# A change to a kernel

A Trainium2 kernel in Tile. Each change is traced through the code before it is run; then its result is given, and at the end why.

## The kernel

This version passes the check below. Parts that the changes do not touch are left out, as marked.

~~~python
import math
from contextlib import ExitStack
import concourse.bass as bass
import concourse.tile as tile
from concourse import mybir
from concourse.masks import make_identity
from concourse._compat import with_exitstack
F32 = mybir.dt.float32
AF = mybir.ActivationFunctionType
ALU = mybir.AluOpType
AX = mybir.AxisListType
PSUM = bass.MemoryType.PSUM
DRAM = bass.MemoryType.DRAM
P = 128
NEG = -1e30
BIG = 3.0e38
def bcast(ap, axis, n):
    ap = ap.unsqueeze(axis)
    shape = list(ap.shape)
    shape[axis] = n
    return ap.broadcast_to(shape)
@with_exitstack
def general_kernel(
# ... lines 24 to 36 left out
    wbT: bass.AP,
# ... lines 38 to 43 left out
    w_outT: bass.AP,
    b_out: bass.AP,
    out: bass.AP,
):
    nc = tc.nc
    S, I, C = x.shape
    CZ = z.shape[2]
    H = wbT.shape[1]
    D0 = C // H
    H1, D1, BAND = 4, 64, 16
    G = 32
    GE = C // G
    NB = I // P
    KC = C // P
# ... lines 58 to 62 left out
    const = ctx.enter_context(tc.tile_pool(name="const", bufs=1))
# ... lines 64 to 66 left out
    ones = const.tile([P, P], F32, name="ones")
    nc.vector.memset(ones, 1.0)
# ... lines 69 to 80 left out
    def load_row(src, name):
        n = src.shape[0]
        t = const.tile([P, n], F32, name=name)
        nc.sync.dma_start(t, src.unsqueeze(0).broadcast_to([P, n]))
# ... lines 85 to 107 left out
    def gn_finish(st, nj, pool, psum, tag):
# ... lines 109 to 113 left out
        ps = psum.tile([P, 512], F32, name=f"gps_{tag}", tag="mm")
# ... lines 115 to 121 left out
        ps2 = psum.tile([P, 512], F32, name=f"gps2_{tag}", tag="mm")
# ... lines 123 to 128 left out
        for dst, src in ((M, mu), (R, rs)):
# ... lines 130 to 137 left out
    GA = min(16, S)
# ... lines 139 to 145 left out
    w_out = load_chunks(w_outT, C, "w_out")
    wb = const.tile([CZ, H], F32, name="wb")
    nc.sync.dma_start(wb, wbT)
# ... lines 149 to 156 left out
    bout_r = load_row(b_out, "bout_r")
# ... lines 158 to 163 left out
    with tc.tile_pool(name="pre", bufs=2) as pre, tc.tile_pool(
        name="pre1", bufs=1
    ) as pre1, tc.tile_pool(name="pre_ps", bufs=2, space=PSUM) as pps:
        lnb_w = pre1.tile([P, KC, P], F32, name="lnb_w")
        for k in range(KC):
            nc.vector.tensor_scalar_mul(lnb_w[:, k, :], ones, lnb_c[:, k : k + 1])
        for w, dst in ((wq, qb), (wk, kb)):
            for m in range(KC):
                ps = pps.tile([P, 512], F32, name="b_ps", tag="mm")
# ... lines 173 to 179 left out
        ps = pps.tile([P, 512], F32, name="b_ps", tag="mm")
# ... lines 181 to 184 left out
        nc.vector.tensor_scalar_mul(lzb_w, ones, lzb_c)
        ps = pps.tile([P, 512], F32, name="b_ps", tag="mm")
        nc.tensor.matmul(ps[:, :H], lzb_w, wb, start=True, stop=True)
# ... lines 188 to 193 left out
        nc.vector.tensor_scalar_mul(wb, wb, lzw_c)
# ... lines 195 to 197 left out
        nga = S // GA
        st0 = pre1.tile([P, G, nga, 6], F32, name="st0")
        JB = 32
        zjobs = [(b, j) for b in range(NB) for j in range(0, I, JB)]
        def z_front(b, j0):
            zt = pre.tile([P, JB, CZ], F32, name="zt", tag="zt", bufs=3)
            nc.sync.dma_start(zt, z[b * P : (b + 1) * P, j0 : j0 + JB, :])
            st = pre.tile([P, JB, 6], F32, name="zst", tag="zst")
            for j in range(JB):
                nc.vector.bn_stats(st[:, j, :], zt[:, j, :])
            mu = pre.tile([P, JB], F32, name="zmu", tag="zmu")
            df = pre.tile([P, JB], F32, name="zdf", tag="zdf")
            var = pre.tile([P, JB], F32, name="zvar", tag="zvar")
            nc.vector.tensor_add(mu, st[:, :, 1], st[:, :, 4])
            nc.vector.tensor_scalar_mul(mu, mu, 0.5)
            nc.vector.tensor_sub(df, st[:, :, 1], st[:, :, 4])
            nc.vector.scalar_tensor_tensor(df, df, 0.25, df, ALU.mult, ALU.mult)
            nc.vector.tensor_add(var, st[:, :, 2], st[:, :, 5])
            nc.vector.scalar_tensor_tensor(var, var, 1.0 / CZ, df, ALU.mult, ALU.add)
            nc.vector.tensor_scalar_add(var, var, 1e-5)
            nc.gpsimd.tensor_tensor(zt, zt, bcast(mu, 2, CZ), ALU.subtract)
            rs = pre.tile([P, JB], F32, name="zrs", tag="zrs")
            nt = pre.tile([P, JB], F32, name="znt", tag="znt")
            nc.scalar.activation(rs, var, AF.Sqrt)
            nc.vector.reciprocal(rs, rs)
            nc.vector.tensor_mul(nt, rs, rs)
            nc.vector.tensor_mul(nt, nt, var)
            nc.vector.tensor_scalar(nt, nt, -0.5, 1.5, ALU.mult, ALU.add)
            nc.vector.tensor_mul(rs, rs, nt)
            return zt, rs
        def z_back(b, j0, zt, rs):
            ps_b = pps.tile([P, JB, H], F32, name="ps_b", tag="bias")
            def project(q, zT):
                for a in range(4):
                    nc.tensor.matmul(ps_b[:, q * 4 + a, :], zT[:, a, :], wb, start=True, stop=True)
            last = None
            for q in range(JB // 4):
                ps_t = pps.tile([P, 512], F32, name="ps_t", tag="zT", bufs=3)
                for a in range(4):
                    nc.tensor.transpose(ps_t[:, a * P : (a + 1) * P], zt[:, q * 4 + a, :], ident)
# ... lines 238 to 248 left out
        per = -(-len(zjobs) // nga)
        behind = None
        for j in range(nga):
# ... lines 252 to 254 left out
            for job in zjobs[j * per : (j + 1) * per]:
                front = z_front(*job)
                if behind is not None:
                    z_back(*behind)
                behind = (*job, *front)
        z_back(*behind)
        M0, R0 = gn_finish(st0, nga, pre1, pps, "l0")
# ... lines 262 to 270 left out
    ) as ps_s, tc.tile_pool(name="ps_t", bufs=2, space=PSUM) as ps_t, tc.tile_pool(
        name="ps_o", bufs=1, space=PSUM
    ) as ps_o:
        def mm(name):
            return ps_mm.tile([P, 512], F32, name=name, tag="mm")
        def prep(p, d):
# ... lines 277 to 280 left out
            nc.sync.dma_start(mj, mask[s0 : s0 + 2, :].unsqueeze(0).broadcast_to([P, 2, I]))
# ... lines 282 to 285 left out
            yield
# ... lines 287 to 295 left out
            yield
# ... lines 297 to 301 left out
            yield
            xgT = sb.tile([P, KC, N2], F32, name="xgT", tag="xgT", bufs=1)
            xnT = sb.tile([P, KC, N2], F32, name="xnT", tag="xnT")
            for dst, src in ((xgT, xg), (xnT, xn)):
                for k in range(KC):
                    ps = mm("ps_x")
# ... lines 308 to 310 left out
                    yield
# ... lines 312 to 314 left out
            for w, src, dst, kind in ((wq, xnT, qT, 0), (wk, xnT, kT, 1), (wg, xgT, gT, 2)):
                for m in range(KC):
                    ps = mm("ps_p")
# ... lines 318 to 327 left out
                    yield
            v = sb.tile([P, 2, NB, C], F32, name="v", tag="v")
            for r in range(2):
                ps = mm("ps_v")
# ... lines 332 to 341 left out
                yield
# ... lines 343 to 350 left out
            yield
# ... lines 352 to 359 left out
        def scores(d, r, hs, row):
# ... lines 361 to 363 left out
            for b in range(NB):
                for h in hs:
                    c, q = divmod(h, P // D0)
                    rs = slice(q * D0, (q + 1) * D0)
# ... lines 368 to 410 left out
        def finish_row(d, r, row, xo):
# ... lines 412 to 416 left out
            ps = mm("ps_r")
# ... lines 418 to 430 left out
            ps = mm("ps_y")
# ... lines 432 to 441 left out
        for _ in prep(0, d):
            pass
        xo = None
        for p in range(NP):
# ... lines 446 to 450 left out
            def drain1():
                r_, h_, e_ = pend1.pop(0)
                pend2.append((r_, h_, values(h_, e_)))
            def drain2():
                r_, h_, eT_ = pend2.pop(0)
# ... lines 456 to 463 left out
            for r, h in work:
                if h == 0:
                    rws.append(
# ... lines 467 to 476 left out
                next(ahead, None)
# ... lines 478 to 485 left out
            for _ in ahead:
# ... lines 487 to 513 left out
    ) as ps_s, tc.tile_pool(name="ps1_t", bufs=2, space=PSUM) as ps_t, tc.tile_pool(
        name="ps1_o", bufs=1, space=PSUM
    ) as ps_o:
        def mm1(name):
            return ps_mm.tile([P, 512], F32, name=name, tag="mm")
        def prep1(p, d):
# ... lines 520 to 524 left out
            nc.gpsimd.tensor_tensor(xt, xt, bcast(bout_r, 1, 2 * NB), ALU.add)
            d["xb"] = xt
            yield
            xgT = sb.tile([P, KC, N2], F32, name="xgT1", tag="xgT")
            for k in range(KC):
                ps = mm1("ps_x1")
# ... lines 531 to 533 left out
                yield
            qT = sb.tile([P, KC, N2], F32, name="qT1", tag="qT")
            kT = sb.tile([P, KC, N2], F32, name="kT1", tag="kT")
            for n, dst in ((0, qT), (1, kT)):
                for m in range(KC):
                    ps = mm1("ps_p1")
# ... lines 540 to 547 left out
                    yield
            v = sb.tile([P, 2, NB, C], F32, name="v1", tag="v")
            vm = sb.tile([KM, 2, C], F32, name="vm1", tag="vm")
            for r in range(2):
                ps = mm1("ps_v1")
# ... lines 553 to 562 left out
                yield
            ps = mm1("ps_vm")
# ... lines 565 to 574 left out
            yield
        def scores1(d, r, c):
# ... lines 577 to 583 left out
            pss = [ps_s.tile([P, 512], F32, name="ps_sc1", tag="s") for _ in range(2)]
            for q0, nq, k0, nk, at in wins:
                for q in range(2):
                    rs = slice(q * D1, (q + 1) * D1)
# ... lines 588 to 635 left out
        def apply1(d, r, c, o, eT, emT):
            for q in range(2):
                hs = slice((2 * c + q) * D1, (2 * c + q + 1) * D1)
# ... lines 639 to 643 left out
        def finish1(d, r, o, yo):
            oT = sb.tile([P, KC, I], F32, name="oT1", tag="oT")
            nc.vector.tensor_copy(oT, o)
            ps = mm1("ps_y1")
            for b in range(NB):
                for k in range(KC):
                    nc.tensor.matmul(
                        ps[:, b * C : (b + 1) * C], oT[:, k, b * P : (b + 1) * P], w_out[:, k, :],
# ... lines 652 to 658 left out
        for _ in prep1(0, d):
            pass
        for p in range(NP):
# ... lines 662 to 665 left out
            def step1():
                r_, c_, e_ = pend1.pop(0)
                pend2.append((r_, c_, values1(*e_)))
            def step2():
                r_, c_, eT_ = pend2.pop(0)
# ... lines 671 to 675 left out
            for r in range(2):
                for c in range(KC):
                    pend1.append((r, c, scores1(d, r, c)))
                    for _ in range(3):
                        next(ahead, None)
# ... lines 681 to 688 left out
            for _ in ahead:
                pass
            nc.sync.dma_start(rows(out, 2 * p, 2), yo)
            d = nxt
@with_exitstack
def fast_kernel(
    ctx: ExitStack,
    tc: tile.TileContext,
    x: bass.AP,
    z: bass.AP,
    mask: bass.AP,
    maskT: bass.AP,
    ln_m_w: bass.AP,
    ln_m_b: bass.AP,
    ln_z_w: bass.AP,
    ln_z_b: bass.AP,
    wqT: bass.AP,
    wkT: bass.AP,
    wvT: bass.AP,
    wbT: bass.AP,
    wgT: bass.AP,
    bg: bass.AP,
    woT: bass.AP,
    bo: bass.AP,
    w_inT: bass.AP,
    b_in: bass.AP,
    w_outT: bass.AP,
    b_out: bass.AP,
    out: bass.AP,
    verdict: bass.AP,
):
    nc = tc.nc
    S, I, C = x.shape
    CZ = z.shape[2]
    H = wbT.shape[1]
    D0 = C // H
    H1, D1, BAND = 4, 64, 16
    G = 32
    GE = C // G
    NB = I // P
    KC = C // P
    NP = S // 2
    N2 = 2 * I
    assert (I, C, CZ, H, D0, NB, KC) == (256, 256, 128, 8, 32, 2, 2)
    QS = 1.0 / math.sqrt(D0)
    QS1 = 1.0 / math.sqrt(D1)
    const = ctx.enter_context(tc.tile_pool(name="const", bufs=1))
    dram = ctx.enter_context(tc.tile_pool(name="dram", bufs=1, space=DRAM))
    ident = const.tile([P, P], F32, name="ident")
    make_identity(nc, ident)
    ones = const.tile([P, P], F32, name="ones")
    nc.vector.memset(ones, 1.0)
    avg = const.tile([P, P], F32, name="avg")
# ... lines 742 to 759 stand in the diff
            nc.vector.bn_stats(st[:, g, j, :], src_tile[:, :, g * GE : (g + 1) * GE])
    def gn_merge(src_tile, n, run, j, pool):
        if j == 0:
            gn_stats(src_tile, n, run, 0)
            return
        st = pool.tile([P, G, 1, 6], F32, name="gst", tag="gst", bufs=2)
        d = pool.tile([P, G, 2], F32, name="gd", tag="gd", bufs=2)
        d2 = pool.tile([P, G, 2], F32, name="gd2", tag="gd2", bufs=2)
        gn_stats(src_tile, n, st, 0)
        new = st.rearrange("p g a (h f) -> p g (a h) f", f=3)
        old = run.rearrange("p g a (h f) -> p g (a h) f", f=3)
        each = n * GE / 2
        nc.vector.tensor_sub(d, new[:, :, :, 1], old[:, :, :, 1])
        nc.vector.scalar_tensor_tensor(d2, d, each * j / (j + 1), d, ALU.mult, ALU.mult)
        nc.vector.tensor_add(d2, d2, new[:, :, :, 2])
        nc.vector.tensor_add(old[:, :, :, 2], old[:, :, :, 2], d2)
        nc.vector.scalar_tensor_tensor(
            old[:, :, :, 1], d, 1.0 / (j + 1), old[:, :, :, 1], ALU.mult, ALU.add
        )
        nc.vector.tensor_add(old[:, :, :, 0], old[:, :, :, 0], new[:, :, :, 0])
    def gn_finish(st, nj, pool, psum, tag):
        mv = pool.tile([P, G, 2], F32, name=f"mv_{tag}", tag="gn_mv")
        for g in range(G):
            nc.vector.bn_aggr(mv[:, g, :], st[:, g, :, :].rearrange("p a b -> p (a b)"))
        mean_p = pool.tile([P, G], F32, name=f"mean_{tag}", tag="gn_a")
        nc.vector.tensor_copy(mean_p, mv[:, :, 0])
        ps = psum.tile([P, 512], F32, name=f"gps_{tag}", tag="mm")
        nc.tensor.matmul(ps[:, :G], avg, mean_p, start=True, stop=True)
        mu = pool.tile([P, G], F32, name=f"mu_{tag}", tag="gn_b")
        nc.vector.tensor_copy(mu, ps[:, :G])
        d = pool.tile([P, G], F32, name=f"d_{tag}", tag="gn_c")
        nc.vector.tensor_sub(d, mean_p, mu)
        nc.vector.tensor_mul(d, d, d)
        nc.vector.tensor_add(d, d, mv[:, :, 1])
        ps2 = psum.tile([P, 512], F32, name=f"gps2_{tag}", tag="mm")
        nc.tensor.matmul(ps2[:, :G], avg, d, start=True, stop=True)
        rs = pool.tile([P, G], F32, name=f"rs_{tag}", tag="gn_d")
        nc.vector.tensor_scalar_add(rs, ps2[:, :G], 1e-5)
        nc.gpsimd.tensor_tensor(rs, rs, mhalf[:, :G], ALU.pow)
        M = const.tile([P, C], F32, name=f"M_{tag}")
        R = const.tile([P, C], F32, name=f"R_{tag}")
        for dst, src in ((M, mu), (R, rs)):
            nc.vector.tensor_copy(dst.rearrange("p (g e) -> p g e", e=GE), bcast(src, 2, GE))
        return M, R
    def gn_apply(dst, src, M, R):
        n = src.shape[1]
        nc.gpsimd.tensor_tensor(dst, src, bcast(M, 1, n), ALU.subtract)
        nc.gpsimd.tensor_tensor(dst, dst, bcast(R, 1, n), ALU.mult)
    def rows(ap, s0, n):
        return ap[s0 : s0 + n].rearrange("s (b p) c -> p (s b) c", p=P)
    GA = min(16, S)
    eb = const.tile([P, H, NB, I], F32, name="eb")
    lnb_c = load_col(ln_m_b, "lnb_c")
    wq = load_chunks(wqT, C, "wq")
# ... lines 814 to 820 stand in the diff
    wg = load_chunks(wgT, C, "wg")
    wo = load_chunks(woT, C, "wo")
    w_in = load_chunks(w_inT, 3 * C, "w_in")
    w_out = const.tile([P, KC, C], F32, name="w_out")
# ... lines 825 to 841 stand in the diff
    vb_r = const.tile([P, C], F32, name="vb_r")
    bz_r = const.tile([P, H], F32, name="bz_r")
    ok = const.tile([P, 32], F32, name="ok")
    done = []
    def check(src, lo, hi, pool):
        n = src.shape[1]
        a = pool.tile([P, 512], F32, name="chk", tag="chk", bufs=1)[:, :n]
        nc.vector.tensor_scalar(a, src, lo, None, ALU.is_gt)
        nc.vector.scalar_tensor_tensor(a, src, hi, a, ALU.is_lt, ALU.mult)
        nc.vector.tensor_reduce(ok[:, len(done) : len(done) + 1], a, AX.X, ALU.min)
        done.append(src)
    def group_pairs(src, g):
        return src[:, :, g * GE : (g + 2) * GE].rearrange("p n (h e) -> p n e h", h=2)
    def moments_steps(run, n, pool, psum, tag):
        ps = psum.tile([P, 512], F32, name=f"gps_{tag}", tag="mm")
        mean_p = pool.tile([P, G], F32, name=f"mean_{tag}", tag="gn_a", bufs=1)
        nc.vector.tensor_copy(mean_p, run[:, :, 1])
        nc.tensor.matmul(ps[:, :G], avg, mean_p, start=True, stop=True)
        yield
        mu = pool.tile([P, G], F32, name=f"mu_{tag}", tag="gn_b", bufs=1)
        nc.vector.tensor_copy(mu, ps[:, :G])
        d = pool.tile([P, G], F32, name=f"d_{tag}", tag="gn_c", bufs=1)
        nc.vector.tensor_sub(d, mean_p, mu)
        nc.vector.tensor_mul(d, d, d)
        nc.vector.scalar_tensor_tensor(d, run[:, :, 2], 1.0 / n, d, ALU.mult, ALU.add)
        ps2 = psum.tile([P, 512], F32, name=f"gps2_{tag}", tag="mm")
        nc.tensor.matmul(ps2[:, :G], avg, d, start=True, stop=True)
        yield
        rs = pool.tile([P, G], F32, name=f"rs_{tag}", tag="gn_d", bufs=1)
        nc.vector.tensor_scalar_add(rs, ps2[:, :G], 1e-5)
        nc.gpsimd.tensor_tensor(rs, rs, mhalf[:, :G], ALU.pow)
        yield
        M = const.tile([P, C], F32, name=f"M_{tag}")
        R = const.tile([P, C], F32, name=f"R_{tag}")
        for dst, src in ((M, mu), (R, rs)):
            nc.vector.tensor_copy(dst.rearrange("p (g e) -> p g e", e=GE), bcast(src, 2, GE))
        yield M, R
    pz = tc.alloc_tile_pool(name="pre_z", bufs=1, side="right")
    px = tc.alloc_tile_pool(name="pre_x", bufs=1, side="left")
    ps_mm = tc.alloc_tile_pool(name="ps_mm", bufs=2, space=PSUM)
    pps = tc.alloc_tile_pool(name="pre_ps", bufs=2, space=PSUM)
    def mm(name):
        return ps_mm.tile([P, 512], F32, name=name, tag="mm")
    def weights():
        lnb_w = pz.tile([P, KC, P], F32, name="lnb_w")
        for k in range(KC):
            nc.vector.tensor_scalar_mul(lnb_w[:, k, :], ones, lnb_c[:, k : k + 1])
        for w, dst in ((wq, qb), (wk, kb)):
            pss = []
            for m in range(KC):
                ps = mm("b_ps")
                for k in range(KC):
                    nc.tensor.matmul(
                        ps[:, 0:1], w[:, k, m * P : (m + 1) * P], lnb_c[:, k : k + 1],
                        start=(k == 0), stop=(k == KC - 1),
                    )
                pss.append(ps)
            yield
            for m in range(KC):
                nc.vector.tensor_copy(dst[:, m : m + 1], pss[m][:, 0:1])
        nc.vector.tensor_scalar_mul(qb, qb, QS)
        ps_v = mm("b_ps")
        for k in range(KC):
            nc.tensor.matmul(ps_v[:, :C], lnb_w[:, k, :], wv[:, k, :], start=(k == 0), stop=(k == KC - 1))
        lzb_w = pz.tile([P, P], F32, name="lzb_w")
        nc.vector.tensor_scalar_mul(lzb_w, ones, lzb_c)
        ps_z = mm("b_ps")
        nc.tensor.matmul(ps_z[:, :H], lzb_w, wb, start=True, stop=True)
        yield
        nc.vector.tensor_copy(vb_r, ps_v[:, :C])
        nc.vector.tensor_copy(bz_r, ps_z[:, :H])
        for k in range(KC):
            nc.vector.tensor_scalar(wq[:, k, :], wq[:, k, :], lnw_c[:, k : k + 1], QS, ALU.mult, ALU.mult)
            nc.vector.tensor_scalar_mul(wk[:, k, :], wk[:, k, :], lnw_c[:, k : k + 1])
            nc.vector.tensor_scalar_mul(wv[:, k, :], wv[:, k, :], lnw_c[:, k : k + 1])
        nc.vector.tensor_scalar_mul(wb, wb, lzw_c)
        for ws in ((wq, wk), (wv,)):
            pss = []
            for w in ws:
                ps = mm("b_ps")
                for k in range(KC):
                    nc.tensor.matmul(ps[:, :C], avg, w[:, k, :], start=(k == 0), stop=(k == KC - 1))
                pss.append(ps)
            if ws == (wv,):
                ps_b = mm("b_ps")
                nc.tensor.matmul(ps_b[:, :H], avg, wb, start=True, stop=True)
            yield
            for w, ps in zip(ws, pss):
                for k in range(KC):
                    nc.vector.scalar_tensor_tensor(w[:, k, :], ps[:, :C], -1.0 / KC, w[:, k, :], ALU.mult, ALU.add)
        nc.vector.tensor_sub(wb, wb, ps_b[:, :H])
        nc.vector.memset(wbz, 0.0)
        for j in range(4):
            nc.vector.tensor_copy(wbz[:, j, j, :], wb)
        yield
        for k in range(KC):
            nc.vector.tensor_scalar_mul(w_in[:, k, 0:C], w_in[:, k, 0:C], QS1)
# ... lines 939 to 960 stand in the diff
                mark(i // (IB // 4))
            nc.vector.bn_stats(
                st[:, i : i + 2, :].rearrange("p i f -> p (i f)"),
                zt[:, i : i + 2, :].rearrange("p i c -> p c i"),
            )
        at = i0 % IS
        if at == 0:
            zrs = pz.tile([P, IS], F32, name="zrs", tag="zrs", bufs=3)
        rs = zrs[:, at : at + IB]
        nc.vector.tensor_scalar(rs, st[:, :, 2], 1.0 / CZ, 1e-5, ALU.mult, ALU.add)
        nc.gpsimd.tensor_tensor(rs, rs, mhalf[:, :IB], ALU.pow)
        return zt, zrs
    def z_back(b, i0, zt, rs):
        nonlocal turned
        at = i0 % IS
        for j in range(at // 16, (at + IB) // 16):
            zTs = []
            for g in range(4):
                ps_t = pps.tile([P, 512], F32, name="ps_t", tag="zT", bufs=3)
                i = (4 * j + g) * 4 - at
                for a in range(4):
                    nc.tensor.transpose(ps_t[:, a * P : (a + 1) * P], zt[:, i + a, :], ident)
                zT = pz.tile([P, 512], F32, name="zT", tag="zT", bufs=10)
                nc.scalar.copy(zT, ps_t)
                zTs.append(zT)
            z_project()
            turned = (b, i0 - at, rs, j, zTs)
    def z_project():
        nonlocal turned, ps_b
        if turned is None:
            return
        (b, i0, rs, j, zTs), turned = turned, None
        if j == 0:
            ps_b = pps.tile([P, 512], F32, name="ps_b", tag="bias", bufs=1)
        for g in range(4):
            nc.tensor.matmul(
                ps_b[32 * g : 32 * (g + 1), :], wbz[:, j].rearrange("p a h -> p (a h)"), zTs[g],
                start=(j == 0), stop=(j == 3),
            )
        if j == 1:
            z_exp()
        if j < 3:
            return
        bT = pz.tile([P, 512], F32, name="bT", tag="bT", bufs=2)
        nc.scalar.copy(bT, ps_b)
        ps_k = pps.tile([P, 4, 4, 4, H], F32, name="ps_k", tag="keys", bufs=1)
        for a in range(4):
            nc.tensor.transpose(
                ps_k[:, a].rearrange("p g j h -> p (g j h)"), bT[:, a * P : (a + 1) * P], ident
            )
        bt = pz.tile([P, IS, H], F32, name="bt", tag="bt", bufs=2)
        for j in range(4):
            q = slice(j * 16, (j + 1) * 16)
            nc.vector.tensor_tensor(
                bt[:, q, :].rearrange("p (g a) h -> p g a h", g=4), ps_k[:, :, :, j, :].rearrange("p a g h -> p g a h"),
                bcast(rs[:, q].rearrange("p (g a) -> p g a", g=4), 3, H), ALU.mult,
            )
        weighed.append((b, i0, bt))
    def z_exp():
        while weighed:
            b, i0, bt = weighed.pop()
            for h in range(H):
                nc.scalar.activation(
                    eb[:, h, :, b * P + i0 // NB : b * P + (i0 + IS) // NB],
                    bt[:, :, h].rearrange("p (u b) -> p b u", b=NB), AF.Exp, bias=bz_r[:, h : h + 1],
                )
    def x_block(j):
# ... lines 1028 to 1035 stand in the diff
        run = pz.tile([P, G, 3], F32, name="run0")
        d = pz.tile([P, nga, G], F32, name="run0_d")
        nc.vector.tensor_reduce(run[:, :, 1], st0[:, :, :, 1].rearrange("p j g -> p g j"), AX.X, ALU.add)
        nc.vector.tensor_scalar_mul(run[:, :, 1], run[:, :, 1], 1.0 / nga)
        nc.vector.tensor_tensor(d, st0[:, :, :, 1], bcast(run[:, :, 1], 1, nga), ALU.subtract)
        nc.vector.scalar_tensor_tensor(d, d, float(each), d, ALU.mult, ALU.mult)
        nc.vector.tensor_tensor(d, d, st0[:, :, :, 2], ALU.add)
        nc.vector.tensor_reduce(run[:, :, 2], d.rearrange("p j g -> p g j"), AX.X, ALU.add)
        return moments_steps(run, nga * each, pz, ps_mm, "l0")
    GB = min(8, S)
    HQ = P // D0
    NT = 2 * NB
    x1 = [dram.tile([GB, I, C], F32, name=f"x1_{j}") for j in range(S // GB)]
    rs_d = [dram.tile([NT * P], F32, name=f"rs_d{p}") for p in range(NP)]
    rsum = dram.tile([NP, HQ, 2, KC, I], F32, name="rsum")
    st1 = const.tile([P, G, 3], F32, name="st1")
    RC = 2 * KC
    pick = const.tile([P, RC, RC, D0 // RC], F32, name="pick")
    nc.vector.memset(pick, 0.0)
    for n in range(RC):
        nc.vector.memset(pick[:, n, n, :], 1.0)
    class Pair:
        def __init__(self, p):
            self.p = p
            self.oT = {}
            self.xt = la.tile([P, NT, C], F32, name="xt", tag="xt", bufs=5)
            nc.sync.dma_start(
                self.xt.rearrange("p (s b) c -> p s (b c)", b=NB),
                x[2 * p : 2 * p + 2].rearrange("s (p b) c -> p s (b c)", b=NB),
            )
        def centre(self):
            self.xg = la.tile([P, NT, C], F32, name="xg", tag="xg", bufs=2)
            nc.gpsimd.tensor_tensor(self.xg, self.xt, bcast(M0, 1, NT), ALU.subtract)
        def scale(self):
            nc.gpsimd.tensor_tensor(self.xg, self.xg, bcast(R0, 1, NT), ALU.mult)
        def residual(self):
            nc.gpsimd.tensor_tensor(self.xt, self.xt, bcast(bo_r, 1, NT), ALU.add)
        def moments(self, r):
            if r == 0:
                self.st = la.tile([P, NT, 6], F32, name="lst", tag="lst", bufs=2)
                self.mv = la.tile([P, NT, 2], F32, name="lmv", tag="lmv", bufs=2)
            for t in range(r * NB, (r + 1) * NB):
                nc.vector.bn_stats(self.st[:, t, :], self.xg[:, t, :])
            if r == 0:
                return
            for t in range(NT):
                nc.vector.bn_aggr(self.mv[:, t, :], self.st[:, t, :])
            self.rs = la.tile([P, NT], F32, name="lrs", tag="lrs", bufs=2)
            nc.vector.tensor_scalar_add(self.rs, self.mv[:, :, 1], 1e-5)
        def root(self):
            nc.gpsimd.tensor_tensor(self.rs, self.rs, mhalf[:, :NT], ALU.pow)
        def send(self, queue=nc.sync):
            queue.dma_start(rs_d[self.p].rearrange("(t p) -> p t", p=P), self.rs)
        def fetch(self, queue=nc.sync):
            self.rs_r = la.tile([P, NT * P], F32, name="rs_r", tag="rs_r", bufs=2)
            queue.dma_start(self.rs_r, rs_d[self.p].unsqueeze(0).broadcast_to([P, NT * P]))
# ... lines 1092 to 1107 left out
        def project(self, which, m):
# ... lines 1109 to 1116 left out
            ps = mm("ps_p")
# ... lines 1118 to 1125 left out
        def values(self, r):
            if r == 0:
                self.v = la.tile([P, 2, NB, C], F32, name="v", tag="v", bufs=2)
            self.ps_v = mm("ps_v")
# ... lines 1130 to 1141 left out
        def scores(self, r, c):
            self.pss = [ps_s.tile([P, 2, NB, I], F32, name="ps_sc", tag="s") for _ in range(2)]
            for b in range(NB):
                for q in range(HQ):
                    rs = slice(q * D0, (q + 1) * D0)
# ... lines 1147 to 1155 left out
        def add_bias(self, r, c, pss):
            es = []
            for a in range(2):
# ... lines 1159 to 1161 left out
                es.append(e)
            eb2 = []
            for a in range(2):
                t = lb.tile([P, 2, I], F32, name="eboth", tag=f"eboth{a}", bufs=2)
                nc.gpsimd.tensor_tensor(t, es[a][:, :, 0, :], es[a][:, :, 1, :], ALU.add)
                eb2.append(t)
# ... lines 1168 to 1189 left out
        def invert(self):
# ... lines 1191 to 1196 left out
            for q in range(HQ):
                nc.sync.dma_start(
                    self.rvb[q * D0 : (q + 1) * D0].rearrange("p r c i -> p (r c i)"),
                    rsum[self.p, q].rearrange("r c i -> (r c i)").unsqueeze(0).broadcast_to([D0, RC * I]),
# ... lines 1201 to 1203 left out
        def out_row(self, r):
            nonlocal xo
# ... lines 1206 to 1208 left out
            self.ps_y = mm("ps_y")
# ... lines 1210 to 1229 left out
    def moments_of(src, j):
        new = st1 if j == 0 else lb.tile([P, G, 3], F32, name="gst", tag="gst", bufs=2)
        for g in range(0, G, 2):
            later.append(lambda g=g: nc.vector.bn_stats(
# ... lines 1234 to 1240 left out
            nc.vector.tensor_sub(d, new[:, :, 1], st1[:, :, 1])
            nc.vector.scalar_tensor_tensor(d2, d, each * j / (j + 1), d, ALU.mult, ALU.mult)
            nc.vector.tensor_add(d2, d2, new[:, :, 2])
            nc.vector.tensor_add(st1[:, :, 2], st1[:, :, 2], d2)
            nc.vector.scalar_tensor_tensor(
                st1[:, :, 1], d, 1.0 / (j + 1), st1[:, :, 1], ALU.mult, ALU.add
            )
        later.append(merge)
    def some(n):
        for _ in range(min(n, len(later))):
            later.pop(0)()
    def nothing(*_):
        pass
    class Nobody:
        def __getattr__(self, name):
            return nothing
    def pair(p):
        return Pair(p) if p < NP else Nobody()
    turned, weighed = None, []
    zrs = ps_b = la = lb = ps_s = ps_o = M0 = R0 = None
    now = nxt = nn = None
    steps = None
    def begin():
        nonlocal steps
        steps = x_moments()
        next(steps)
    def take():
        nonlocal la, now
        px.release()
        la = tc.alloc_tile_pool(name="l0_early", bufs=1, side="left", reuse_waits="tile")
        now = pair(0)
    def norm():
        nonlocal M0, R0, nxt
        M0, R0 = next(steps)
        now.centre()
        now.scale()
        nxt = pair(1)
    def weigh():
        nonlocal nn
        now.moments(0)
        now.moments(1)
        now.root()
        nn = pair(2)
    plan = {
        (0, 4): begin, (1, 1): lambda: next(steps), (1, 3): lambda: next(steps), (1, 4): take, (2, 3): norm,
        (3, 4): weigh,
        (5, 3): lambda: now.send(nc.scalar),
        (6, 4): lambda: now.turn([mm("ps_x") for _ in range(KC)]),
        (7, 2): lambda: now.fetch(nc.scalar),
        (7, 4): lambda: now.normal(),
# ... lines 1291 to 1309 stand in the diff
                    ended = n
            mark(4)
        assert not plan
        z_back(*behind)
        z_project()
        z_exp()
        now.project("qT", 0)
        now.project("kT", 0)
        for f in ("centre", "scale"):
            getattr(nxt, f)()
        for r in range(2):
            nxt.moments(r)
    pps.release()
    pz.release()
    lb = tc.alloc_tile_pool(name="l0_late", bufs=1, side="right", reuse_waits="tile")
    ps_s = tc.alloc_tile_pool(name="ps_s", bufs=2, space=PSUM, reuse_waits="tile")
    ps_o = tc.alloc_tile_pool(name="ps_o", bufs=1, space=PSUM, reuse_waits="tile")
    ov = ps_o.tile([P, I], F32, name="ps_ov")
    su = ps_o.tile([P, I], F32, name="ps_su")
    with tc.manual_schedule():
        old = was = Nobody()
        es = nn3 = None
        for p in range(NP):
            nxt.root()
            nxt.send()
            ps = now.scores(0, 0)
            e = now.add_bias(0, 0, ps)
            was.apply(1, 1, es)
            was.gate(1, 1)
            was.invert()
            nxt.fetch()
            nn.centre()
            if p == 0:
                nxt.residual()
            now.project("qT", 1)
            now.project("kT", 1)
            some(1)
            now.values(0)
            now.keep_values(0)
            es = e
            ps = now.scores(0, 1)
            e = now.add_bias(0, 1, ps)
            nn.scale()
            if p == 0:
                now.residual()
            now.apply(0, 0, es)
            now.project("gT", 0)
            now.gate(0, 0)
            old.out_row(1)
            some(1)
# ... lines 1360 to 1373 left out
            es = e
            ps = now.scores(1, 1)
            e = now.add_bias(1, 1, ps)
            was.normalize(1)
            nn.residual()
            now.apply(1, 0, es)
            now.gate(1, 0)
            nxt.project("qT", 0)
            nxt.project("kT", 0)
            nn.moments(1)
            some(3)
            was.out_row(0)
            was.keep_row(0)
            es = e
            old, was, now, nxt, nn = was, now, nxt, nn, nn3
        was.apply(1, 1, es)
        was.gate(1, 1)
        was.invert()
        old.out_row(1)
        old.keep_row(1)
        for r in range(2):
            was.normalize(r)
            was.out_row(r)
            was.keep_row(r)
        some(len(later))
    *_, (M1, R1) = moments_steps(st1, S * NB * GE, lb, ps_mm, "l1")
    for pool in (lb, la, ps_o, ps_s, ps_mm):
        pool.release()
    KB, NK = 64, I // 64
    W = KB + 2 * BAND
    def q0(k):
        return min(max(k * KB - BAND, 0), I - W)
    def half(k):
        return slice((k % 2) * KB, (k % 2 + 1) * KB)
    bw = const.tile([P, NK // 2, W], F32, name="bw")
    nc.gpsimd.memset(bw, 1.0)
    for k in range(NK):
        off = q0(k) - k * KB
        for sign in (1, -1):
            nc.gpsimd.affine_select(
                out=bw[half(k), k // 2, :], in_=bw[half(k), k // 2, :], compare_op=ALU.is_ge, fill=0.0,
                base=BAND + sign * off, pattern=[[sign, W]], channel_multiplier=-sign,
            )
    DH = P // H1
    LATE = 8
    rsum1 = dram.tile([NP, H1, 2, I], F32, name="rsum1")
    with tc.tile_pool(name="l1", bufs=2) as sb, tc.tile_pool(
        name="l1s", bufs=4
    ) as sm, tc.tile_pool(name="ps1_mm", bufs=2, space=PSUM) as ps_mm, tc.tile_pool(
        name="ps1_s", bufs=1, space=PSUM
# ... lines 1424 to 1436 stand in the diff
            ps = mm1("ps_mr")
            for n, src in enumerate((M1, R1)):
                nc.tensor.transpose(ps[:, n * P : (n + 1) * P], src[:, k * P : (k + 1) * P], ident)
            nc.vector.tensor_scalar_mul(nM1[:, k : k + 1], ps[:, 0:1], -1.0)
            nc.vector.tensor_copy(R1c[:, k : k + 1], ps[:, P : P + 1])
            nc.vector.tensor_scalar_mul(w_in[:, k, :], w_in[:, k, :], R1c[:, k : k + 1])
        o_eo = [ps_o.tile([P, 2, I], F32, name=f"ps_o1_{n}", tag=f"o{n}") for n in range(2)]
        su_eo = [ps_o.tile([P, I], F32, name=f"ps_su1_{n}", tag=f"su{n}") for n in range(2)]
        for n in range(2):
            nc.vector.memset(o_eo[n], 0.0)
            nc.vector.memset(su_eo[n], 0.0)
        class Pair1:
            def __init__(self, p):
                self.p = p
                s0 = 2 * p
                self.xt = sb.tile([P, 2 * NB, C], F32, name="xt1", tag="xt", bufs=4)
                nc.sync.dma_start(self.xt, rows(x1[s0 // GB], s0 % GB, 2))
                self.es, self.oT = {}, {}
            def turn(self, k):
                if k == 0:
                    self.xgT = sb.tile([P, KC, N2], F32, name="xgT1", tag="xgT")
                ps = mm1("ps_x1")
                for t in range(2 * NB):
                    nc.tensor.transpose(ps[:, t * P : (t + 1) * P], self.xt[:, t, k * P : (k + 1) * P], ident)
                nc.scalar.activation(self.xgT[:, k, :], ps, AF.Identity, bias=nM1[:, k : k + 1])
                if k == KC - 1:
                    nc.gpsimd.tensor_tensor(self.xt, self.xt, bcast(bout_r, 1, 2 * NB), ALU.add)
            def project(self, which, m):
                n = ("qT", "kT").index(which)
                if m == 0:
                    setattr(self, which, sb.tile([P, KC, N2], F32, name=f"{which}1", tag=which))
                ps = mm1("ps_p1")
                for k in range(KC):
                    nc.tensor.matmul(
                        ps, w_in[:, k, n * C + m * P : n * C + (m + 1) * P], self.xgT[:, k, :],
                        start=(k == 0), stop=(k == KC - 1),
                    )
                nc.scalar.activation(
                    getattr(self, which)[:, m, :], ps, AF.Identity, bias=bin_c[:, n * KC + m : n * KC + m + 1]
                )
            def values(self, r):
                if r == 0:
                    self.v = sb.tile([P, 2, NB, C], F32, name="v1", tag="v")
                ps = mm1("ps_v1")
                for b in range(NB):
                    t = r * NB + b
                    for k in range(KC):
                        nc.tensor.matmul(
                            ps[:, b * C : (b + 1) * C], self.xgT[:, k, t * P : (t + 1) * P], w_in[:, k, 2 * C : 3 * C],
                            start=(k == 0), stop=(k == KC - 1),
                        )
                nc.scalar.copy(self.v[:, r, :, :].rearrange("p b c -> p (b c)"), ps)
            def scores(self, r):
                ps = ps_s.tile([P, 2, 512], F32, name="ps_sc1", tag="s")
                at = lambda q, c, j: ps[:, q, (c * 2 + j) * W : (c * 2 + j + 1) * W]
                for c in range(KC):
                    for k in range(NK):
                        for q in range(2):
                            rs = slice(q * D1, (q + 1) * D1)
# ... lines 1496 to 1509 left out
            def apply(self, r):
                e = self.es[r]
                for a in range(3):
                    for j in range(NK // 2):
                        for h in range(H1):
                            for k in (2 * j, 2 * j + 1):
                                at = slice(h * DH, (h + 1) * DH)
                                n = k % 2
                                to = o_eo[n][at, a, q0(k) : q0(k) + W] if a < 2 else su_eo[n][at, q0(k) : q0(k) + W]
                                w = (self.v[half(k), r, j, h * D1 + a * DH : h * D1 + (a + 1) * DH] if a < 2
                                     else ones[half(k), :DH])
# ... lines 1521 to 1542 left out
            def out_row(self, r):
                if r == 0:
                    self.yo = sb.tile([P, 2 * NB, C], F32, name="yo", tag="yo")
                ps = mm1("ps_y1")
                for b in range(NB):
                    for k in range(KC):
                        nc.tensor.matmul(
                            ps[:, b * C : (b + 1) * C], self.oT[r][:, k, b * P : (b + 1) * P], w_out[:, k, :],
# ... lines 1551 to 1564 left out
        def check_all(src, lo, hi):
            for i in range(0, src.shape[1], 512):
                n = min(512, src.shape[1] - i)
                checks.append(lambda i=i, n=n: check(src[:, i : i + n], lo, hi, sm))
# ... lines 1569 to 1587 left out
        with tc.manual_schedule():
            was = Nobody()
            for p in range(NP - 1):
# ... lines 1591 to 1610 left out
                if checks and p > 0:
                    checks.pop(0)()
# ... lines 1613 to 1630 left out
        ps = mm1("ok_ps")
        nc.tensor.matmul(ps[:, 0:1], ones, tot, start=True, stop=True)
# ... lines 1633 to 1642 left out
def kernel(**inputs):
# ... lines 1644 to 1654 left out
    first = lambda a: a[0]
    x_shape = tuple(inputs["x"].shape)
    given = [
        ("x", laid("x", first)),
        ("z", laid("L0_conv_z", first)),
        ("mask", laid("L0_conv_msa_mask", first)),
# ... lines 1661 to 1668 left out
        ("wbT", laid("L0_conv_Wb", t)),
# ... lines 1670 to 1675 left out
        ("w_outT", laid("L1_conv_w_out", t)),
# ... lines 1677 to 1680 left out
    for name, a in given:
        arrays[f"in_{name}_dram"] = a
        args.append(
            nc.dram_tensor(f"in_{name}_dram", a.shape, _mybir.dt.from_np(a.dtype), kind="ExternalInput").ap()
        )
    args.append(nc.dram_tensor("out_0_dram", x_shape[1:], _mybir.dt.float32, kind="ExternalOutput").ap())
# ... lines 1687 to 1690 left out
~~~

## The check

Each version is built for the chip and then run in the instruction-level simulator with its race detector on. The run must end, and the outputs must be finite and agree with the reference within bounds. A version can fail by a data race, a semaphore race, a deadlock, NaN or inf, wrong values, a read of memory that it has not written, or a refusal by the build. The simulator fills memory that was never written with NaN and refuses most reads of bytes that still belong to an earlier tile. Tile gives a tile its slot at its first write; tiles of one tag take their slots in the order in which the code first writes them, while other ready work may be reordered; a deadlock over slots is found when the kernel is built. The race detector takes semaphore waits and drains, with what follows from them, as order. Queue order serves between TensorE's matmuls and transposes, except in the row-tile case below; on another engine it does not order a compute instruction's write after an earlier compute instruction's read, whatever the distance. It also counts as data races, when nothing orders them, two engines on one PSUM bank and 32-partition quadrant, reads included; two matmuls from different row tiles of one tiling mode into one bank and quadrant; and two Pool instructions in which different Q7 cores both read or both write the same 16 partitions, the cores being counted from each operand's start partition. A wait on an engine's compute instruction covers its earlier compute instructions. Most reads of SBUF or PSUM bytes last written under another tensor's name are refused, padding included.

## Change 1, to the kernel above

~~~diff
--- before.py
+++ after.py
@@ -742,18 +742,22 @@
     nc.vector.memset(avg, 1.0 / P)
     mhalf = const.tile([P, 64], F32, name="mhalf")
     nc.vector.memset(mhalf, -0.5)
+    queued = []
+    def load(n):
+        for _ in range(min(n, len(queued))):
+            nc.scalar.dma_start(*queued.pop(0))
     def load_chunks(src, n, name):
         t = const.tile([P, src.shape[0] // P, n], F32, name=name)
-        nc.scalar.dma_start(t, src.rearrange("(k p) n -> p k n", p=P))
+        queued.append((t, src.rearrange("(k p) n -> p k n", p=P)))
         return t
     def load_col(src, name):
         t = const.tile([P, src.shape[0] // P], F32, name=name)
-        nc.scalar.dma_start(t, src.rearrange("(k p) -> p k", p=P))
+        queued.append((t, src.rearrange("(k p) -> p k", p=P)))
         return t
     def load_row(src, name):
         n = src.shape[0]
         t = const.tile([P, n], F32, name=name)
-        nc.scalar.dma_start(t, src.unsqueeze(0).broadcast_to([P, n]))
+        queued.append((t, src.unsqueeze(0).broadcast_to([P, n])))
         return t
     def gn_stats(src_tile, n, st, j):
         for g in range(G):
@@ -814,7 +818,7 @@
     wk = load_chunks(wkT, C, "wk")
     wv = load_chunks(wvT, C, "wv")
     wb = const.tile([CZ, H], F32, name="wb")
-    nc.scalar.dma_start(wb, wbT)
+    queued.append((wb, wbT))
     lnw_c = load_col(ln_m_w, "lnw_c")
     lzw_c = load_col(ln_z_w, "lzw_c")
     lzb_c = load_col(ln_z_b, "lzb_c")
@@ -825,17 +829,17 @@
     for a in range(KC):
         for h in range(H1):
             n = P // H1
-            nc.scalar.dma_start(w_out[h * n : (h + 1) * n, a, :], w_outT[(2 * h + a) * n : (2 * h + a + 1) * n, :])
+            queued.append((w_out[h * n : (h + 1) * n, a, :], w_outT[(2 * h + a) * n : (2 * h + a + 1) * n, :]))
     bg_c = load_col(bg, "bg_c")
     bin_c = load_col(b_in[0 : 2 * C], "bin_c")
     bo_r = load_row(bo, "bo_r")
     bv_c = const.tile([P, KC], F32, name="bv_c")
     for h in range(H1):
         n = P // H1
-        nc.scalar.dma_start(
+        queued.append((
             bv_c[h * n : (h + 1) * n, :],
             b_in[2 * C + h * D1 : 2 * C + (h + 1) * D1].rearrange("(a i) -> i a", i=n),
-        )
+        ))
     bout_r = load_row(b_out, "bout_r")
     qb = const.tile([P, KC], F32, name="qb")
     kb = const.tile([P, KC], F32, name="kb")
@@ -939,22 +943,31 @@
         nc.vector.tensor_scalar_mul(bin_c[:, 0:KC], bin_c[:, 0:KC], QS1)
         nc.vector.tensor_scalar_mul(bg_c, bg_c, 0.5)
         nc.vector.tensor_scalar_mul(wo.rearrange("p k n -> p (k n)"), wo.rearrange("p k n -> p (k n)"), 0.5)
+        bv_w = pz.tile([P, KC, P], F32, name="bv_w")
+        for k in range(KC):
+            nc.vector.tensor_scalar_mul(bv_w[:, k, :], ones, bv_c[:, k : k + 1])
+        ps = mm("ps_bo")
+        for k in range(KC):
+            nc.tensor.matmul(ps[:, :C], bv_w[:, k, :], w_out[:, k, :], start=(k == 0), stop=(k == KC - 1))
+        yield
+        nc.vector.tensor_add(bout_r, bout_r, ps[:, :C])
     nga = S // GA
     st0 = pz.tile([P, nga, G, 3], F32, name="st0")
     IB, IS = 32, 64
     zjobs = [(b, i) for b in range(NB) for i in range(0, I, IB)]
     z_rows = z.rearrange("(u t) (p b) c -> t p u (b c)", t=NB, b=NB)
     wbz = pz.tile([P, 4, 4, H], F32, name="wbz")
-    def z_front(b, i0, first):
-        nonlocal zrs
+    def z_load(b, i0, parts=1):
         zt = pz.tile([P, IB, CZ], F32, name="zt", tag="zt", bufs=3)
-        n = 2 if first else 1
-        for u in range(n):
-            part = slice(u * IB // n, (u + 1) * IB // n)
+        for u in range(parts):
+            part = slice(u * IB // parts, (u + 1) * IB // parts)
             nc.sync.dma_start(
                 zt[:, part].rearrange("p (u b) c -> p u (b c)", b=NB),
                 z_rows[b, :, (i0 + part.start) // NB : (i0 + part.stop) // NB, :],
             )
+        return zt
+    def z_front(b, i0, zt):
+        nonlocal zrs
         st = pz.tile([P, IB, 3], F32, name="zst", tag="zst", bufs=2)
         for i in range(0, IB, 2):
             if i % (IB // 4) == 0 and i:
@@ -1028,8 +1041,6 @@
         xa = px.tile([P, GA * NB, C], F32, name="xa", tag="xa", bufs=2)
         nc.sync.dma_start(xa, x[j * GA : (j + 1) * GA].rearrange("s i c -> (s i) c").rearrange("(p n) c -> p n c", p=P))
         for g in range(0, G, 2):
-            if g % (G // 4) == 0 and g:
-                next(prepare, None)
             nc.vector.bn_stats(st0[:, j, g : g + 2, :].rearrange("p g f -> p (g f)"), group_pairs(xa, g))
     def x_moments():
         each = GA * NB * GE
@@ -1291,19 +1302,29 @@
     }
     ended = None
     def mark(quarter):
-        if n > 0:
+        if n == 1 and quarter < 4 or n == 6:
             next(prepare, None)
         if ended is not None:
             plan.pop((n - ended, quarter), nothing)()
     behind, nx, n = None, 0, 0
     prepare = weights()
     with tc.manual_schedule():
+        zts = [z_load(*zjobs[0], 2)]
+        load(8)
+        zts.append(z_load(*zjobs[1]))
         for n, job in enumerate(zjobs):
-            front = z_front(*job, n == 0)
+            front = z_front(*job, zts.pop(0) if zts else z_load(*job))
+            if n == 0:
+                next(prepare)
+                next(prepare)
+            else:
+                load(4)
+                if n == 1:
+                    next(prepare)
             if behind is not None:
                 z_back(*behind)
             behind = (*job, *front)
-            if nx < nga and nx * 9 <= n * nga:
+            if nx < n and nx < nga:
                 x_block(nx)
                 nx += 1
                 if nx == nga:
@@ -1424,13 +1445,6 @@
     ) as ps_s, tc.tile_pool(name="ps1_o", bufs=1, space=PSUM) as ps_o:
         def mm1(name):
             return ps_mm.tile([P, 512], F32, name=name, tag="mm")
-        bv_w = const.tile([P, KC, P], F32, name="bv_w")
-        for k in range(KC):
-            nc.vector.tensor_scalar_mul(bv_w[:, k, :], ones, bv_c[:, k : k + 1])
-        ps = mm1("ps_bo")
-        for k in range(KC):
-            nc.tensor.matmul(ps[:, :C], bv_w[:, k, :], w_out[:, k, :], start=(k == 0), stop=(k == KC - 1))
-        nc.vector.tensor_add(bout_r, bout_r, ps[:, :C])
         nM1 = const.tile([P, KC], F32, name="nM1")
         R1c = const.tile([P, KC], F32, name="R1c")
         for k in range(KC):
~~~

### Trace

1. Hunks, in order.
 - Loaders: `load_chunks`, `load_col` and `load_row` now append `(t, src)` to `queued`; `load(n)` pops from the front and issues on `nc.scalar`.
 - `wb`, `w_out` and `bv_c` loads are queued as well.
 - `weights()` gains `bv_w` (pool `pz`), `ps_bo` (tag `mm`), one yield and the `bout_r` addition.
 - `z_front` splits into `z_load` (tag `zt`, bufs=3) and `z_front(b, i0, zt)`.
 - `x_block` loses its `next(prepare, None)`.
 - `mark` and the main loop get a new timetable; x blocks start under `nx < n`.
 - The last phase loses `bv_w`, `ps_bo` and the `bout_r` addition.

2. Queue order, counted by hand: 1 `lnb_c`, 2 `wq`, 3 `wk`, 4 `wv`, 5 `wb`, 6 `lnw_c`, 7 `lzw_c`, 8 `lzb_c`, 9 `wg`, 10 `wo`, 11 `w_in`, 12–19 `w_out` (KC·H1 = 8 pieces), 20 `bg_c`, 21 `bin_c`, 22 `bo_r`, 23–26 `bv_c`, 27 `bout_r`. `load(8)` issues 1–8 before the loop. Then `load(4)` runs for every n ≥ 1: n=1 takes 9–12, n=2 13–16, n=3 17–20, n=4 21–24, n=5 25–27. There are 2·256/32 = 16 jobs, so the queue empties at n=5.

3. Is any weight read in program order ahead of its DMA? The stages of `weights()` between yields are:
 - 1: `wq`, `lnb_c`.
 - 2: `wk`, `qb`.
 - 3: `wv`, `lzb_c`, `wb`.
 - 4: `vb_r`, `bz_r`, `lnw_c`, `lzw_c`.
 - 5: `wv` centred.
 - 6: `wb`, `wbz`.
 - 7: `w_in`, `bin_c`, `bg_c`, `wo`, `bv_c`, `w_out`.
 - Tail: `bout_r`.

 At n=0 two `next(prepare)` run stages 1 and 2, on loads 1–3. Stages 3–6 need loads 4–8, all in the first batch. Stage 7 needs loads up to 26.

4. When does stage 7 run? `mark` fires `next(prepare, None)` for `n == 1 and quarter < 4 or n == 6`. The n=1 front calls `mark(1)`, `mark(2)`, `mark(3)` (i = 8, 16, 24): stages 3, 4, 5. Then `load(4)` and `if n == 1: next(prepare)` run stage 6. The `mark(4)` ending n=1 does not advance it. Nothing advances until n=6, where quarter 1 runs stage 7 and quarter 2 the tail. The queue was empty after n=5, so `w_out`, `bv_c` and `bout_r` are written first. Later quarters of n=6 find the generator exhausted and take the default.

5. `z_back` for job 0 runs at n=1, after stage 6. Its first `z_project` returns on `turned is None`; the second reads `wbz[:, j]`. The writer `nc.vector.tensor_copy(wbz[:, j, j, :], wb)` is in stage 6, already emitted. Tile derives the DVE-to-TensorE wait from that write. `z_exp` reads `bz_r`, written in stage 4 on the same trip. Order closed by the unconditional-on-n=1 `next(prepare)` preceding `z_back(*behind)`.

6. The two `mm` slots: can a third tile be needed before a held one is read? Stage 1 holds two; resuming copies them out before stage 2 allocates two. Stage 3 resumes with the `kb` copies, then takes `ps_v` and `ps_z`. Stage 4 copies both, then takes `wq`/`wk` sums; stage 5 consumes those, then takes the `wv` sum and `ps_b`; stage 6 consumes both. Stage 7 takes one and the tail releases it. Never more than two.

7. Could `ps_bo` collide with `moments_steps`? The tightest case is ended = 5: `begin` at (0,4) holds one tile; n=6 quarter 1 takes `ps_bo` as the second, then the plan's (1,1) step copies the first to `mu` before `matmul(ps2…)`. `ps2` is first written after that copy, so its slot is freed by an earlier instruction. Quarter 2 reads `ps_bo`, quarter 3 reads `ps2`. If ended = 4, the moments finish at n=5 quarter 3. If ended = 8, `ps_bo` is long gone. No cycle in these cases.

8. Does `assert not plan` hold? The last key is (7, 4). Block j now runs at n = j+1, so ended = nga, and 15 − nga ≥ 7 needs nga ≤ 8. S is not printed. The old rule ended at n = ceil(9(nga−1)/nga), which the passing kernel needed at most 8, giving nga ≤ 9. Only nga = 9 (S from 144 to 159) would break; for nga = 8 the end stays at 8, for nga = 4 it moves from 7 to 4. An S of 64 or 128 would satisfy it. A small residue of doubt remains.

9. Earlier ended and moved steps: `take` at (1,4) releases `px` one trip after the last `x_block`, and `x_moments` runs at (0,4) with all `st0` slices written. `project("qT", 0)` still comes after the loop. `residual`, reading `bo_r` (load 22), comes in the later section. Weight stages 1–6 are finished by n=1, before any plan entry, which starts at (0,4) with ended ≥ 1.

10. `zt` slots: jobs 0 and 1 load ahead, job 2 loads at n=2 into slot 3, job 3 at n=3 into slot 1. Readers of job 0's tile are `bn_stats` at n=0 and the transposes in `z_back` at n=1, all emitted earlier. At n=15, job 15 takes slot 1 from job 12, whose `z_back` ran at n=13. Two DMAs write halves of job 0; both carry their own dependency. `zts.pop(0) if zts else z_load(*job)` gives each job exactly one tile.

11. Do the late ACT DMAs stall? Const tiles are single, fresh slots, so they need no earlier reader, and the ACT queue meets nothing circular. Sync and Scalar issue are both legal HWDGE, with no cast or transpose.

12. `bv_w` is P × 256 fp32, 1024 bytes per partition, moved from `const` to `pz`: the early total is unchanged and the later one falls. Its only reader is the stage 7 matmul, before `pz.release()`. `ps[:, :C]` is 256 fp32, half a bank. The addition on VectorE has one PSUM input, legal under the Trainium skill's PSUM page.

13. Values: `bout_r + bv·w_out` uses `w_out` and `bv_c`, neither scaled in `weights()`; `bin_c` scaling touches only q and k. The printed readers of `bout_r` are in `Pair1.turn`, later. The removed block's writes are all replaced, and `ps_mr` takes its own `mm1` tiles. The sum is the same.

14. Weighing: no printed path shows a read ahead of a write, a slot cycle or a changed value. The riskiest access is the first `wbz` read at n=1, closed by `next(prepare)` under `if n == 1`. The remaining risk is the unseen S against `assert not plan`. The forecast is that it will pass.

Verdict before the run: it passes the check (chance of passing: 88 in 100).

### Result

The version passed the check. It also gave the right result on a Trainium2 chip.

## Why change 1 passed

A near version read memory that it had not written, or went out of bounds:

~~~text
RuntimeError: Attempt to read data for sbuf tensor wbz_111 (id: 35) accessed memory that's uninitialized
~~~

From that version to this one:

~~~diff
--- before.py
+++ after.py
@@ -944,4 +944,12 @@
         nc.vector.tensor_scalar_mul(bg_c, bg_c, 0.5)
         nc.vector.tensor_scalar_mul(wo.rearrange("p k n -> p (k n)"), wo.rearrange("p k n -> p (k n)"), 0.5)
+        bv_w = pz.tile([P, KC, P], F32, name="bv_w")
+        for k in range(KC):
+            nc.vector.tensor_scalar_mul(bv_w[:, k, :], ones, bv_c[:, k : k + 1])
+        ps = mm("ps_bo")
+        for k in range(KC):
+            nc.tensor.matmul(ps[:, :C], bv_w[:, k, :], w_out[:, k, :], start=(k == 0), stop=(k == KC - 1))
+        yield
+        nc.vector.tensor_add(bout_r, bout_r, ps[:, :C])
     nga = S // GA
     st0 = pz.tile([P, nga, G, 3], F32, name="st0")
@@ -1295,5 +1303,5 @@
     ended = None
     def mark(quarter):
-        if n == 1 or (n, quarter) == (6, 4):
+        if n == 1 and quarter < 4 or n == 6:
             next(prepare, None)
         if ended is not None:
@@ -1312,4 +1320,6 @@
             else:
                 load(4)
+                if n == 1:
+                    next(prepare)
             if behind is not None:
                 z_back(*behind)
@@ -1436,11 +1446,4 @@
         def mm1(name):
             return ps_mm.tile([P, 512], F32, name=name, tag="mm")
-        bv_w = const.tile([P, KC, P], F32, name="bv_w")
-        for k in range(KC):
-            nc.vector.tensor_scalar_mul(bv_w[:, k, :], ones, bv_c[:, k : k + 1])
-        ps = mm1("ps_bo")
-        for k in range(KC):
-            nc.tensor.matmul(ps[:, :C], bv_w[:, k, :], w_out[:, k, :], start=(k == 0), stop=(k == KC - 1))
-        nc.vector.tensor_add(bout_r, bout_r, ps[:, :C])
         nM1 = const.tile([P, KC], F32, name="nM1")
         R1c = const.tile([P, KC], F32, name="R1c")
~~~

The weak spot is the first read of `wbz`. `weights()` is a generator, and its sixth resumption writes `nc.vector.memset(wbz, 0.0)` and the `tensor_copy` calls. At n=0 two `next(prepare)` run. At n=1 `z_front` calls `mark(1)`, `mark(2)` and `mark(3)` (i = 8, 16, 24), which makes five. `z_back(*behind)` for job 0 follows, and its second `z_project` reads `wbz[:, j]` with j = 0. The sixth resumption comes in between, from `if n == 1:` / `next(prepare)`, placed before `z_back`.

The near version lacked that line. Its `if n == 1 or (n, quarter) == (6, 4):` left the sixth resumption to `mark(4)`, at the end of trip n=1, after `z_back`. So the matmul stood in the program ahead of any write. The message names `wbz_111` as uninitialized; it does not name the instruction, but this matmul is the only printed reader of `wbz`.

The deciding rule comes from the code and the message: Tile makes a read wait for a write of its tile only if the code has already emitted that write, and a read emitted before any write of its tile meets bytes that the tile has not written.

The new seventh part reads `bv_c` and `w_out` at n=6, and the tail adds into `bout_r` there. The condition `n == 6` gives both their turns. No run of the near version on a chip is shown.

The trace in hindsight. The forecast was right. Step 5, with the stage count of step 4, decided it: `next(prepare)` under `if n == 1` emits the `wbz` writes before job 0's `z_back`.

Three statements are false. Step 3 lists `wv` as centred in stage 5; stage 5 centres `wq` and `wk` and only emits the `wv` sum, and `wv` is centred in stage 6. Step 5 has `z_exp` reading `bz_r` "on the same trip"; `bz_r` is written at n=1, but `weighed` is first filled at n=3 (j = 3), so the first read of it is at n=4. Step 13 says the scaling of `bin_c` touches "only q and k"; `bin_c[:, 0:KC]` is the q part alone.

Step 8 left a doubt resting on the unprinted S against `assert not plan`; the pass settles that for the tested shape.

To carry over. When a generator's parts are spread over loop marks, count the `next` calls up to the first reader of each tile it writes, and check that the writing part is resumed earlier in program order, not at a mark at the end of the same trip.
